# A change to a kernel

A Trainium2 kernel in Tile for eight cores. Each change is traced through the code before it is run; then its result is given, and at the end why.

## The inputs

From the reference program:

~~~python
kernel_name = 'mk_prb_d1_jaxref_r8_ab3586'
~~~

The reference program's inputs, by name, type and shape, before any split over the cores:

~~~text
L0_attn_input_seq_embs: bfloat16 [1, 2048, 256]
L0_attn_Wq: bfloat16 [256, 256]
L0_attn_Wk: bfloat16 [256, 256]
L0_attn_Wv: bfloat16 [256, 256]
L0_ffn_w_ln1: bfloat16 [256]
L0_ffn_wq: bfloat16 [256, 256]
L0_ffn_bq: bfloat16 [256]
L0_ffn_wk: bfloat16 [256, 256]
L0_ffn_bk: bfloat16 [256]
L0_ffn_wv: bfloat16 [256, 256]
L0_ffn_bv: bfloat16 [256]
L0_ffn_wo: bfloat16 [256, 256]
L0_ffn_w_ln2: bfloat16 [256]
L0_ffn_w_router: bfloat16 [256, 8]
L0_ffn_w_gate_e: bfloat16 [8, 256, 176]
L0_ffn_w_up_e: bfloat16 [8, 256, 176]
L0_ffn_w_down_e: bfloat16 [8, 176, 256]
L0_ffn_w_sh_gate: bfloat16 [256, 704]
L0_ffn_w_sh_up: bfloat16 [256, 704]
L0_ffn_w_sh_down: bfloat16 [704, 256]
L0_ffn_w_sh_eg: bfloat16 [256, 1]
~~~

## The kernel

This version passes the check below.

~~~python
import contextlib
import numpy as np
import ml_dtypes
import concourse.bass as bass
from concourse.kernels.custom_comms.mesh import tile_mesh_allgather_device
from concourse import mybir
F32 = mybir.dt.float32
BF = mybir.dt.bfloat16
FH = mybir.dt.float16
I32 = mybir.dt.int32
A = mybir.AluOpType
ACT = mybir.ActivationFunctionType
AX = mybir.AxisListType
ET = mybir.EngineType
RG = [list(range(8))]
EB = 82.0
L_LO, L_HI = 1.5e-34, 1e37
def input_shard_spec():
    return {}
def _consts():
    inv = 1.0 / 1000000.0 ** (np.arange(0, 16, 2, dtype=np.float64) / 16)
    ang = np.arange(2048, dtype=np.float64)[:, None] * inv[None, :]
    ang = np.concatenate([ang, ang], 1)
    cos, sin = np.cos(ang), np.sin(ang)
    sgn = np.where(np.arange(16) < 8, -1.0, 1.0)[None, :]
    rt = np.concatenate([cos * 0.25, sin * sgn * 0.25, cos, sin * sgn], 1)
    mA = np.zeros((16, 16))
    for dp in range(16):
        for h in range(16):
            if h < 15 - dp:
                mA[dp, h] = -30000.0
    sel9 = np.zeros((9, 17 * 128))
    for c in range(2112):
        sel9[min(c // 176, 8), c] = 1
    ks = np.zeros((128, 132))
    ks[0, [0, 64]] = 1.0
    ks[1, [32, 96]] = 1.0
    ks[:, 128] = 1.002 / 2
    ks[:, 129] = 1.0
    ks[[0, 32, 64, 96], 129] = 0.0
    ks[0:2, 0:128] *= 1.006 / 4
    return dict(
        ks=np.concatenate([np.eye(128), ks], 1).astype(np.float32),
        rt=rt.astype(np.float16),
        ident=np.eye(128).astype(np.float16),
        identb=np.eye(128).astype(ml_dtypes.bfloat16),
        mA=np.tile(mA.reshape(1, 256), (128, 1)).astype(np.float16),
        sel9=sel9.astype(np.float16),
    )
def kernel(tc, ins, outs):
    nc = tc.nc
    out = outs[0]
    I = {k.replace("L0_ffn_", "").replace("L0_attn_", "a_"): v[tuple([slice(None)] * len(v.shape))] for k, v in ins.items()}
    x = I["a_input_seq_embs"]
    C = {k: nc.inline_tensor(v, name="cst_" + k) for k, v in _consts().items()}
    V, S, G, T, SP = nc.vector, nc.scalar, nc.gpsimd, nc.tensor, nc.sync
    with contextlib.ExitStack() as st:
        st.enter_context(tc.block(schedule_with_timeline_sim=True))
        sb = st.enter_context(tc.sbuf_pool(name="sb", bufs=1))
        wk = st.enter_context(tc.sbuf_pool(name="wk", bufs=2))
        pp = st.enter_context(tc.sbuf_pool(name="pp", bufs=6))
        ps_s = st.enter_context(tc.psum_pool(name="ps_s", bufs=3))
        ps_a = st.enter_context(tc.psum_pool(name="ps_a", bufs=1))
        ps_m = st.enter_context(tc.psum_pool(name="ps_m", bufs=1))
        def t_(shape, dt, name, pool=sb, **k):
            return pool.tile(shape, dt, name=name, **k)
        def psm(dt=F32, n=512):
            return ps_m.tile([128, n], dt, name="m", tag="m")
        def pss(dt=F32, n=512):
            return ps_s.tile([128, 2, n], dt, name="s", tag="s")
        avb = ps_a.tile([128, 512], F32, name="avb")
        av = avb[:, 0:256]
        pid = SP.partition_id()
        xo = t_([128, 2, 256], BF, "xo")
        rt = t_([128, 2, 64], FH, "rt")
        xv = x[0].rearrange("(t n) c -> n t c", t=2)
        SP.dma_start(out=xo[:], in_=xv[bass.ds(pid * 128, 128)])
        rv = C["rt"][:, :].rearrange("(t n) c -> n t c", t=2)
        SP.dma_start(out=rt[:], in_=rv[bass.ds(pid * 128, 128)])
        wst = t_([128, 2, 768], BF, "wst")
        bia = t_([128, 512], BF, "bia")
        def ldw(i, n):
            S.dma_start(out=wst[:, :, 256 * i:256 * i + 256], in_=I[n].rearrange("(t p) c -> p t c", p=128))
        idt = t_([128, 128], FH, "idt")
        S.dma_start(out=idt[:], in_=C["ident"][:, :])
        identh = idt[:]
        wln1 = t_([128, 2], BF, "wln1")
        S.dma_start(out=wln1[:], in_=I["w_ln1"].rearrange("(t p) -> p t", p=128))
        ldw(0, "wq")
        ldw(1, "wk")
        ldw(2, "wv")
        mskA = t_([128, 256], FH, "mskA")
        maskA = mskA[:]
        kst = t_([128, 260], F32, "kst")
        identf, ksel, ksel1 = kst[:, 0:128], kst[0:2, 128:256], kst[:, 257:258]
        S.dma_start(out=kst[:], in_=C["ks"][:, :])
        for i, n in enumerate(["bq", "bk"]):
            SP.dma_start(out=bia[:, 256 * i:256 * i + 256], in_=I[n].unsqueeze(0).to_broadcast([128, 256]))
        identb = t_([128, 128], BF, "identb")
        SP.dma_start(out=identb[:], in_=C["identb"][:, :])
        wA = t_([128, 3, 2, 256], BF, "wA")
        for i, n in enumerate(["a_Wq", "a_Wk", "a_Wv"]):
            SP.dma_start(out=wA[:, i, :, :], in_=I[n].rearrange("(t p) c -> p t c", p=128))
        SP.dma_start(out=mskA[:], in_=C["mA"][:, :])
        wo = t_([128, 2, 256], BF, "wo")
        SP.dma_start(out=wo[:], in_=I["wo"].rearrange("(s p) c -> p s c", p=128))
        wln2 = t_([128, 2], BF, "wln2")
        SP.dma_start(out=wln2[:], in_=I["w_ln2"].rearrange("(t p) -> p t", p=128))
        wr = t_([128, 2, 9], BF, "wr")
        SP.dma_start(out=wr[:, :, 0:8], in_=I["w_router"].rearrange("(t p) e -> p t e", p=128))
        SP.dma_start(out=wr[:, :, 8:9], in_=I["w_sh_eg"].rearrange("(t p) e -> p t e", p=128))
        wrh = t_([128, 2, 9], BF, "wrh")
        G.tensor_scalar(wrh[:], wr[:], 0.5, None, A.mult)
        bvT = t_([128, 2], BF, "bvT")
        SP.dma_start(out=bvT[:], in_=I["bv"].rearrange("(t p) -> p t", p=128))
        sel9 = t_([9, 17 * 128], FH, "sel9")
        SP.dma_start(out=sel9[:], in_=C["sel9"][:, :])
        qa = [t_([128, 1024], FH, f"qa{t}") for t in range(2)]
        ka = [t_([128, 1024], FH, f"ka{t}") for t in range(2)]
        qf = [t_([128, 1024], FH, f"qf{t}") for t in range(2)]
        vext = [t_([128, 8, 64], BF, f"vext{t}") for t in range(2)]
        vsend = [t_([128, 8, 2, 32], BF, f"vsend{t}") for t in range(2)]
        qkp = [t_([128, 8, 2, 2, 32], FH, f"qkp{t}") for t in range(2)]
        eb = t_([128, 1], F32, "eb")
        for t in range(2):
            V.memset(qkp[t][:], 0.0)
            V.memset(qkp[t][:, :, 1, :, 0:1], -1.0)
            G.memset(vsend[t][:, :, :, 16:32], 0.0)
            G.memset(vsend[t][:, :, :, 16:17], 1.0)
        kbm = [t_([2, 16], F32, f"kbm{t}") for t in range(2)]
        kmat = [t_([128, 8], F32, f"kmat{t}") for t in range(2)]
        kpad = t_([128, 2, 272], FH, "kpad")
        vpad = t_([128, 2, 272], FH, "vpad")
        G.memset(kpad[:], 0.0)
        G.memset(vpad[:], 0.0)
        def rsqrt(y, v, shape, pool):
            V.tensor_scalar(y.bitcast(I32), v.bitcast(I32), -0.5, 1597463007.0, A.mult, A.add)
            a = pool.tile(shape, F32, name="rsa", tag="rsa")
            for _ in range(2):
                V.tensor_tensor(out=a[:], in0=v, in1=y, op=A.mult)
                V.scalar_tensor_tensor(out=a[:], in0=a[:], scalar=-0.5, in1=y, op0=A.mult, op1=A.mult)
                V.scalar_tensor_tensor(out=y, in0=a[:], scalar=1.5, in1=y, op0=A.add, op1=A.mult)
        pwr = t_([128, 1], F32, "pwr")
        G.memset(pwr[:], -0.5)
        s6 = t_([128, 2, 6], F32, "s6")
        mv = t_([128, 2, 2], F32, "mv")
        xc = t_([128, 2, 256], FH, "xc")
        vs = t_([128, 2, 2], F32, "vs")
        sd = t_([128, 2, 2], F32, "sd")
        rr = t_([128, 2, 2], F32, "rr")
        for t in range(2):
            V.bn_stats(s6[:, t, :], xo[:, t, :])
            V.bn_aggr(mv[:, t, :], s6[:, t, :])
            V.tensor_scalar(xc[:, t, :], xo[:, t, :], mv[:, t, 0:1], None, A.subtract)
            V.tensor_scalar(vs[:, t, 0:1], mv[:, t, 1:2], 1.0 + 1e-6, 1e-11, A.mult, A.add)
            V.tensor_scalar(vs[:, t, 1:2], mv[:, t, 1:2], 1e-5, None, A.add)
            S.activation(sd[:, t, :], vs[:, t, :], ACT.Sqrt)
            V.reciprocal(rr[:, t, :], sd[:, t, :])
        w1f = t_([128, 2], F32, "w1f")
        V.tensor_copy(w1f[:], wln1[:])
        w2f = t_([128, 2], F32, "w2f")
        G.tensor_copy(w2f[:], wln2[:])
        hT = t_([128, 2, 2, 128], FH, "hT")
        def project(t):
            pt = pss(FH, 1024)
            for kt in range(2):
                T.transpose(pt[:, kt, 0:128], xc[:, t, 128 * kt:128 * kt + 128], identh)
            for kt in range(2):
                V.tensor_scalar(hT[:, t, kt, :], pt[:, kt, 0:128], w1f[:, kt:kt + 1], None, A.mult)
            pj = pss()
            for x_ in (1, 0):
                for kt in range(2):
                    T.matmul(pj[:, x_, 0:256], lhsT=hT[:, t, kt, :], rhs=wst[:, kt, 256 * x_:256 * x_ + 256],
                             start=kt == 0, stop=kt == 1)
            pv = psm()
            for kt in range(2):
                T.matmul(pv[:, 0:256], lhsT=hT[:, t, kt, :], rhs=wst[:, kt, 512:768], start=kt == 0, stop=kt == 1)
            qk = wk.tile([128, 2, 16, 16], FH, name="qk")
            rtv = rt[:, t, :].rearrange("p (x s e) -> p x s e", x=2, s=2)
            t1 = wk.tile([128, 2, 16, 16], FH, name="t1")
            t2 = wk.tile([128, 2, 16, 16], FH, name="t2")
            sqs = wk.tile([128, 2, 16, 16], F32, name="sqs")
            n2 = wk.tile([128, 2, 16], F32, name="n2")
            for x_ in (1, 0):
                V.scalar_tensor_tensor(out=qk[:, x_].rearrange("p h d -> p (h d)"), in0=pj[:, x_, 0:256], scalar=rr[:, t, 0:1],
                                       in1=bia[:, 256 * x_:256 * x_ + 256], op0=A.mult, op1=A.add)
                S.activation(sqs[:, x_].rearrange("p h d -> p (h d)"), qk[:, x_].rearrange("p h d -> p (h d)"), ACT.Square)
                for hf in range(2):
                    (V, G)[x_].tensor_tensor(out=t2[:, x_, :, 8 * hf:8 * hf + 8], in0=qk[:, x_, :, 8 - 8 * hf:16 - 8 * hf],
                                             in1=rtv[:, x_, 1, 8 * hf:8 * hf + 8].unsqueeze(1).to_broadcast([128, 16, 8]),
                                             op=A.mult)
            V.tensor_tensor(out=t1[:], in0=qk[:], in1=rtv[:, :, 0, :].unsqueeze(2).to_broadcast([128, 2, 16, 16]), op=A.mult)
            kn = wk.tile([128, 16], F32, name="kn")
            qn = qkp[t][:, :, 0, :, 0]
            if t == 0:
                V.tensor_reduce(n2[:, 1, :], sqs[:, 1], axis=AX.X, op=A.add)
                S.activation(kn[:], n2[:, 1, :], ACT.Sqrt)
                V.tensor_reduce(n2[:, 0, :], sqs[:, 0], axis=AX.X, op=A.add)
                S.activation(qn, n2[:, 0, :].rearrange("p (s e) -> p s e", e=2), ACT.Sqrt)
            else:
                for x_ in (1, 0):
                    V.tensor_reduce(n2[:, x_, :], sqs[:, x_], axis=AX.X, op=A.add)
                ny = wk.tile([128, 2, 16], F32, name="ny")
                G.tensor_scalar(ny[:].bitcast(I32), n2[:].bitcast(I32), 0.5, 532487669.0, A.mult, A.add)
                nr = wk.tile([128, 2, 16], F32, name="nr")
                V.reciprocal(nr[:], ny[:])
                G.tensor_tensor(out=nr[:], in0=n2[:], in1=nr[:], op=A.mult)
                G.tensor_tensor(out=ny[:], in0=ny[:], in1=nr[:], op=A.add)
                G.tensor_scalar(kn[:], ny[:, 1, :], 0.5, None, A.mult)
                G.tensor_scalar(qn, ny[:, 0, :].rearrange("p (s e) -> p s e", e=2), 0.5, None, A.mult)
            S.activation(vsend[t][:, :, :, 0:16], pv[:, 0:256].rearrange("p (s h d) -> p s h d", s=8, h=2), ACT.Copy,
                         scale=rr[:, t, 0:1])
            if t == 0:
                warm = t_([128, 1], F32, "warm")
                S.activation(warm[:], n2[:, 0, 0:1], ACT.Exp, scale=0.0)
                V.tensor_scalar(eb[:], warm[:], EB, None, A.mult)
            for x_ in range(2):
                V.tensor_tensor(out=qkp[t][:, :, x_, :, 1:17],
                                in0=t1[:, x_].rearrange("p (s e) d -> p s e d", e=2),
                                in1=t2[:, x_].rearrange("p (s e) d -> p s e d", e=2), op=A.add)
            yield
            kT = pss()[:, 0, :]
            T.transpose(kT[0:16, 0:128], kn[:], identf)
            kmx = wk.tile([16, 1], F32, name="kmx")
            V.tensor_reduce(kmx[:], kT[0:16, 0:128], axis=AX.X, op=A.max)
            pq = psm(FH, 1024)
            for i in range(8):
                T.transpose(pq[:, 128 * i:128 * i + 128], qkp[t][:, i].rearrange("p x e d -> p (x e d)"), identh)
            qkT = t_([128, 8, 128], FH, f"qkT{t}")
            S.activation(qkT[:, 0:4, :].rearrange("p i n -> p (i n)"), pq[:, 0:512], ACT.Copy)
            V.tensor_copy(qkT[:, 4:8, :].rearrange("p i n -> p (i n)"), pq[:, 512:1024])
            with tc.collective(replica_groups=RG, shared_outs=[kbm[t][:, 0:8], qa[t][0:64, :], ka[t][0:64, :], vext[t][:]],
                               sems=3) as cc:
                s0, s1, s2 = cc.sems
                n0 = cc.remote_dma_broadcast_einops(kbm[t][:, 0:8].rearrange("e (r n) -> e r n", n=1), kmx[:], remote_sem=s0,
                                                    rearrange="R (S e) n -> S e R n")
                n = 0
                for x_ in range(2):
                    n += cc.remote_dma_broadcast_einops((qa, ka)[x_][t][0:64, :].rearrange("p (r n) -> p r n", r=8),
                                                        qkT[64 * x_:64 * x_ + 64], remote_sem=s1, rearrange="R p S n -> S p R n")
                n2_ = cc.remote_dma_broadcast_einops(vext[t][:], vsend[t][:].rearrange("p s h f -> p s (h f)"),
                                                     remote_sem=s2, rearrange="R p S f -> S p R f")
                cc.wait_inc(s0, n0, acquire=[kbm[t][:, 0:8]])
                cc.wait_inc(s1, n, acquire=[qa[t][0:64, :], ka[t][0:64, :]])
                cc.wait_inc(s2, n2_, acquire=[vext[t][:]])
            yield
        def shifts(t):
            V.tensor_tensor_scan(kbm[t][:, 8:16], kbm[t][:, 0:8], kbm[t][:, 0:8], kbm[0][:, 15:16] if t else 0.0, A.max, A.max)
            pk = pss()[:, 0, :]
            T.matmul(pk[:, 0:8], lhsT=ksel, rhs=kbm[t][:, 8:16], start=True, stop=True)
            S.activation(kmat[t][:], pk[:, 0:8], ACT.Identity, bias=ksel1)
        wg = t_([128, 2, 2112], BF, "wg")
        wu = t_([128, 2, 2112], BF, "wu")
        wd = t_([128, 17, 256], BF, "wd")
        def load_experts(part):
            def gate(*regions):
                if part:
                    for r_ in regions:
                        G.tensor_copy(r_, vext[part - 1][0:r_.shape[0], 0, 0:1])
            def routed(w, n, kt):
                gate(w[:, kt, 0:1])
                SP.dma_start(out=w[:, kt, 0:1408].rearrange("p (e i) -> p e i", e=8),
                             in_=I[n][:, 128 * kt:128 * kt + 128, :].rearrange("e p i -> p e i"))
            def shared(w, n):
                gate(w[:, 0, 1408:1409])
                SP.dma_start(out=w[:, :, 1408:2112], in_=I[n].rearrange("(t p) i -> p t i", p=128))
            if part == 0:
                routed(wg, "w_gate_e", 0)
                shared(wg, "w_sh_gate")
            elif part == 1:
                routed(wg, "w_gate_e", 1)
                shared(wu, "w_sh_up")
            else:
                routed(wu, "w_up_e", 0)
                routed(wu, "w_up_e", 1)
                gate(wd[:, 0, 0:1], wd[:, 11, 0:1], wd[0:64, 16, 0:1])
                SP.dma_start(out=wd[:, 0:11, :], in_=I["w_down_e"].rearrange("e i h -> (e i) h").rearrange("(t p) h -> p t h", p=128))
                SP.dma_start(out=wd[:, 11:16, :], in_=I["w_sh_down"][0:640, :].rearrange("(t p) h -> p t h", p=128))
                SP.dma_start(out=wd[0:64, 16, :], in_=I["w_sh_down"][640:704, :])
        load_experts(0)
        def prep(c):
            t, lc = c // 2, 512 * (c % 2)
            for b in range(4 * (c % 2), 4 * (c % 2) + 4):
                o, i_, k_ = qf[t][0:64, 128 * b:128 * b + 128], qa[t][0:64, 128 * b:128 * b + 128], kmat[t][0:64, b:b + 1]
                if c == 0 and b < 2:
                    S.activation(o, i_, ACT.Copy, scale=k_)
                else:
                    V.tensor_scalar(o, i_, k_, None, A.mult)
            if c:
                SP.dma_start(out=qf[t][64:128, lc:lc + 512], in_=qf[t][0:64, lc:lc + 512])
            if c % 2 == 0:
                SP.dma_start(out=ka[t][64:128, :], in_=ka[t][0:64, :])
        pcap = t_([128, 128], BF, "pcap")
        G.memset(pcap[:], 3.0e38)
        G.affine_select(out=pcap[:], in_=pcap[:], pattern=[[1, 128]], compare_op=A.is_ge, fill=0.0, base=0,
                        channel_multiplier=-1)
        csend = [t_([128, 8, 2, 32], F32, f"csend{t}") for t in range(2)]
        crecv = [t_([128, 16, 32], F32, f"crecv{t}") for t in range(2)]
        ptiles = {}
        last_p = [None]
        def scores(c, kb, s=None, mask=False):
            t, lc = c // 2, 512 * (c % 2)
            w0 = max(0, kb - 4 * c) * 128
            s = pss() if s is None else s
            for h in range(2):
                g = 32 * (h + 2 * (kb % 2 if 4 * c + kb >= 8 else 0))
                m = mask and kb >= 4 * c
                for a, b in ((w0 + 128, 512), (w0, w0 + 128)) if m else ((w0, 512),):
                    if a < b:
                        T.matmul(s[:, h, a:b], lhsT=ka[kb // 8][g:g + 32, 128 * (kb % 8):128 * (kb % 8) + 128],
                                 rhs=qf[t][g:g + 32, lc + a:lc + b], start=True, stop=not (m and a == w0),
                                 tile_position=(g, 0))
                if m:
                    T.matmul(s[:, h, w0:w0 + 128], lhsT=cmask[:], rhs=identh, start=False, stop=True)
            return s
        def expo(c, kb, s, p=None):
            w0 = max(0, kb - 4 * c) * 128
            p = pp.tile([128, 2, 512], BF, name="p") if p is None else p
            S.activation(p[:, :, w0:512], s[:, :, w0:512], ACT.Exp, bias=eb[:])
            if kb >= 4 * c:
                V.tensor_tensor(out=p[:, :, w0:w0 + 128], in0=p[:, :, w0:w0 + 128],
                                in1=pcap[:].unsqueeze(1).to_broadcast([128, 2, 128]), op=A.min)
            ptiles[c, kb] = p
            last_p[0] = p
        def avm(c, kb):
            b0 = max(0, kb - 4 * c)
            p = ptiles.pop((c, kb))
            for h in range(2):
                for j in range(4):
                    T.matmul(av[32 * j:32 * j + 32, 128 * h + 32 * b0:128 * h + 128].rearrange("p (b i) -> p b i", i=32),
                             lhsT=vext[kb // 8][:, kb % 8, 32 * h:32 * h + 32],
                             rhs=p[:, h, :].rearrange("k (b j i) -> k j b i", j=4, i=32)[:, j, b0:, :],
                             start=kb == 0 and h == 0, stop=kb == 4 * c + 3 and h == 1, tile_position=(0, 32 * j))
            if kb == 4 * c + 3:
                for h in range(2):
                    V.transpose(csend[c // 2][:, 4 * (c % 2):4 * (c % 2) + 4, h, :],
                                av[:, 128 * h:128 * h + 128].rearrange("p (b e) -> p b e", e=32))
        def exchange(t):
            with tc.collective(replica_groups=RG, shared_outs=[crecv[t][:]], sems=1) as cc:
                (rs,) = cc.sems
                n = cc.remote_dma_broadcast_einops(crecv[t][:].rearrange("p (r h) f -> p r (h f)", h=2),
                                                   csend[t][:].rearrange("p s h f -> p s (h f)"),
                                                   remote_sem=rs, rearrange="R p S f -> S p R f")
                cc.wait_inc(rs, n, acquire=[crecv[t][:]])
        cmask = t_([128, 128], FH, "cmask")
        G.memset(cmask[:], 0.0)
        G.affine_select(out=cmask[:], in_=cmask[:], pattern=[[-1, 128]], compare_op=A.is_ge, fill=-60000.0, base=0,
                        channel_multiplier=1)
        onef = t_([128, 1], F32, "onef")
        G.memset(onef[:], 1.0)
        def guard():
            ge = t_([128, 2, 16], F32, "ge")
            for t in range(2):
                lv = csend[t][:].rearrange("p s h f -> p (s h) f")[:, :, 16]
                G.tensor_scalar(ge[:, t, :], lv, L_LO, None, A.is_ge)
                V.scalar_tensor_tensor(out=ge[:, t, :], in0=lv, scalar=L_HI, in1=ge[:, t, :], op0=A.is_le, op1=A.mult)
            okc = t_([128, 1], F32, "okc")
            V.tensor_reduce(okc[:], ge[:].rearrange("p t s -> p (t s)"), axis=AX.X, op=A.min)
            pc = psm()
            T.matmul(pc[0:1, 0:1], lhsT=okc[:], rhs=onef[:], start=True, stop=True)
            mine = t_([1, 1], F32, "mine")
            V.tensor_copy(mine[:], pc[0:1, 0:1])
            every = t_([1, 8], F32, "every")
            tile_mesh_allgather_device(tc, every[:].rearrange("p (r n) -> p r n", n=1), mine[:], "R p n -> S p R n",
                                       replica_groups=RG)
            low = t_([1, 1], F32, "low")
            V.tensor_reduce(low[:], every[:], axis=AX.X, op=A.min)
            flag = t_([1, 1], I32, "flag")
            V.tensor_scalar(flag[:], low[:], 127.5, None, A.is_lt)
            return flag
        def true_max():
            qz = [t_([64, 1024], FH, f"qz{t}") for t in range(2)]
            mt = t_([128, 16, 4, 32], FH, "mt")
            V.memset(mt[:], 0.0)
            V.memset(eb[:], 0.0)
            dup = t_([64, 128], FH, "dup")
            for i in range(2):
                V.tensor_copy(dup[:, 64 * i:64 * i + 64], idt[0:64, 0:64])
            for t in range(2):
                V.tensor_scalar(qz[t][:], qa[t][0:64, :], ksel1[0:64], None, A.mult)
            for b in range(16):
                t, q0 = b // 8, 128 * (b % 8)
                mm = wk.tile([128, 2, 4], F32, name="mm")
                for h in range(2):
                    for seg in range(b // 4 + 1):
                        nb = min(4, b + 1 - 4 * seg)
                        s = pss()
                        diag = 4 * seg + nb - 1 == b
                        T.matmul(s[:, 0, 0:128 * nb], lhsT=qz[t][32 * h:32 * h + 32, q0:q0 + 128],
                                 rhs=ka[seg // 2][32 * h:32 * h + 32, 512 * (seg % 2):512 * (seg % 2) + 128 * nb],
                                 start=True, stop=not diag, tile_position=(32 * h, 0))
                        if diag:
                            T.matmul(s[:, 0, 128 * nb - 128:128 * nb], lhsT=identh, rhs=cmask[:], start=False, stop=True)
                        V.tensor_reduce(mm[:, h, seg:seg + 1], s[:, 0, 0:128 * nb], axis=AX.X, op=A.max)
                    for g in (h, h + 2):
                        V.tensor_reduce(mt[:, b, g, 0:1], mm[:, h, 0:b // 4 + 1], axis=AX.X, op=A.max)
                s = pss()
                T.matmul(s[:, 0, 0:128], lhsT=dup[:], rhs=qz[t][:, q0:q0 + 128], start=True, stop=False)
                T.matmul(s[:, 0, 0:128], lhsT=mt[:, b, :, :].rearrange("p g e -> p (g e)"), rhs=identh, start=False, stop=True)
                V.tensor_copy(qf[t][:, q0:q0 + 128], s[:, 0, 0:128])
        def redo():
            true_max()
            for c, kb in units:
                expo(c, kb, scores(c, kb, mask=True))
                avm(c, kb)
            for t in range(2):
                exchange(t)
                for _ in tail(t, t == 1):
                    pass
        xn = t_([128, 2, 256], F32, "xn")
        xnb = t_([128, 2, 256], FH, "xnb")
        xnT = t_([128, 2, 2, 128], FH, "xnT")
        waT = t_([128, 2, 3, 256], BF, "waT")
        base = t_([128, 2, 256], F32, "base")
        bx = t_([128, 2, 256], F32, "bx")
        xnv = t_([128, 2, 256], F32, "xnv")
        bvr = t_([128, 2, 128], BF, "bvr")
        G.tensor_copy(bvr[:], bvT[:].unsqueeze(2).to_broadcast([128, 2, 128]))
        qA = [t_([128, 256], FH, f"qA{t}") for t in range(2)]
        def prepA():
            for t in range(2):
                V.tensor_scalar(xn[:, t, :], xo[:, t, :], mv[:, t, 0:1], rr[:, t, 1:2], A.subtract, A.mult)
                G.tensor_copy(xnb[:, t, :], xn[:, t, :])
            yield
            pw = pss(BF, 1024)
            for i in range(3):
                pwv = pw[:, i // 2, 512 * (i % 2):512 * (i % 2) + 512].rearrange("p (k o) -> p k o", k=2)
                for it in range(2):
                    for ot in range(2):
                        T.transpose(pwv[:, it, 128 * ot:128 * ot + 128], wA[:, i, ot, 128 * it:128 * it + 128], identb)
                S.activation(waT[:, :, i, :].rearrange("p k (d h) -> p k h d", d=16),
                             pwv.rearrange("p k (h d) -> p k h d", h=16), ACT.Copy)
            px = psm(FH, 1024)
            pxv = px[:, 0:512].rearrange("p (t k n) -> p t k n", t=2, k=2)
            for t in range(2):
                for kt in range(2):
                    T.transpose(pxv[:, t, kt, :], xnb[:, t, 128 * kt:128 * kt + 128], identh)
            V.tensor_copy(xnT[:], pxv)
            yield
            pa = pss()
            for i in range(3):
                o = pa[:, i // 2, 256 * (i % 2):256 * (i % 2) + 256]
                for it in range(2):
                    T.matmul(o, lhsT=xnT[:, 0, it, :], rhs=waT[:, it, i, :], start=it == 0, stop=it == 1)
                S.activation((qA[0][:], kpad[:, 0, 16:272], vpad[:, 0, 16:272])[i], o, ACT.Copy)
            yield
        def prepB():
            pb = psm()
            for kt in range(2):
                T.matmul(pb[:, 0:256], lhsT=bvr[:, kt, :], rhs=wo[:, kt, :], start=kt == 0, stop=kt == 1)
            V.tensor_tensor(out=xnv[:], in0=pb[:, 0:256].unsqueeze(1).to_broadcast([128, 2, 256]), in1=xn[:], op=A.add)
            yield
            for i in range(3):
                if i != 1:
                    pa = psm()
                o = pa[:, 256 * (i % 2):256 * (i % 2) + 256]
                for it in range(2):
                    T.matmul(o, lhsT=xnT[:, 1, it, :], rhs=waT[:, it, i, :], start=it == 0, stop=it == 1)
                V.tensor_copy((qA[1][:], kpad[:, 1, 16:272], vpad[:, 1, 16:272])[i], o)
                yield
        def win(tl, t, outer, inner, d0, nd):
            b = tl[:, t, :]
            return bass.AP(b.tensor, b.offset + 1 + d0 * outer, [b.ap[0], (outer, nd), (inner, 16), (1, 16)])
        def branchA(t, eng1, eng2):
            prod = t_([128, 16, 16, 16], FH, "prod", wk)
            hp = t_([128, 8, 16, 16], FH, "hp", wk)
            def products(mk, eng):
                for d0 in range(0, 16, 2):
                    eng.tensor_tensor(out=prod[:, d0:d0 + 2], in0=mk(d0)[0], in1=mk(d0)[1], op=A.mult)
                    if d0 >= 8 and d0 % 4 == 2:
                        V.tensor_tensor(out=hp[:, d0 - 10:d0 - 6], in0=prod[:, d0 - 10:d0 - 6], in1=prod[:, d0 - 2:d0 + 2], op=A.add)
                    if d0 % 4 == 2:
                        yield
            qv = qA[t][:].rearrange("p (d h) -> p d h", d=16)
            yield from products(lambda d0: (qv[:, d0:d0 + 2].unsqueeze(2).to_broadcast([128, 2, 16, 16]),
                                            win(kpad, t, 16, 1, d0, 2)), eng1)
            hf = hp[:].rearrange("p d a b -> p d (a b)")
            V.tensor_tensor(out=hf[:, 0:4], in0=hf[:, 0:4], in1=hf[:, 4:8], op=A.add)
            V.tensor_tensor(out=hf[:, 0:2], in0=hf[:, 0:2], in1=hf[:, 2:4], op=A.add)
            yield
            sA = wk.tile([128, 256], F32, name="sA")
            V.tensor_tensor(out=sA[:], in0=hf[:, 0], in1=hf[:, 1], op=A.add)
            V.tensor_tensor(out=sA[:], in0=sA[:], in1=maskA, op=A.add)
            mA = wk.tile([128, 16], F32, name="mA")
            pSv = sA[:].rearrange("p (e h) -> p e h", e=16)
            V.tensor_reduce(mA[:], pSv.rearrange("p e h -> p h e"), axis=AX.X, op=A.max)
            dA = wk.tile([128, 16, 16], F32, name="dA")
            V.tensor_tensor(out=dA[:], in0=pSv, in1=mA[:].unsqueeze(1).to_broadcast([128, 16, 16]), op=A.subtract)
            pA = wk.tile([128, 16, 16], FH, name="pA")
            if t:
                yield
            S.activation(pA[:], dA[:], ACT.Exp)
            yield
            lA = wk.tile([128, 16], F32, name="lA")
            V.tensor_reduce(lA[:], pA[:].rearrange("p e h -> p h e"), axis=AX.X, op=A.add)
            rA = wk.tile([128, 16], F32, name="rA")
            V.reciprocal(rA[:], lA[:])
            prod = t_([128, 16, 16, 16], FH, "prod", wk, tag="prod")
            hp = t_([128, 8, 16, 16], FH, "hp", wk, tag="hp")
            yield from products(lambda d0: (pA[:, d0:d0 + 2].unsqueeze(2).to_broadcast([128, 2, 16, 16]),
                                            win(vpad, t, 1, 16, d0, 2)), eng2)
            hf = hp[:].rearrange("p d a b -> p d (a b)")
            V.tensor_tensor(out=hf[:, 0:4], in0=hf[:, 0:4], in1=hf[:, 4:8], op=A.add)
            V.tensor_tensor(out=hf[:, 0:2], in0=hf[:, 0:2], in1=hf[:, 2:4], op=A.add)
            yield
            sO = wk.tile([128, 256], F32, name="sO")
            V.tensor_tensor(out=sO[:], in0=hf[:, 0], in1=hf[:, 1], op=A.add)
            oA = wk.tile([128, 256], F32, name="oA")
            V.tensor_tensor(out=oA[:].rearrange("p (h d) -> p h d", h=16), in0=sO[:].rearrange("p (d h) -> p h d", d=16),
                            in1=rA[:].unsqueeze(2).to_broadcast([128, 16, 16]), op=A.mult)
            G.tensor_tensor(out=bx[:, t, :], in0=oA[:], in1=xo[:, t, :], op=A.add)
            yield
        oall = [t_([128, 8, 256], BF, f"oall{t}") for t in range(2)]
        def tail(t, last):
            def psc(dt=F32, n=256):
                if not last:
                    return psm(dt, 512 if dt == F32 else 1024)[:, 0:n]
                return avb[:, 0:n] if dt == F32 else avb[:, 0:n // 2].bitcast(dt)
            rl = wk.tile([128, 16], F32, name="rl")
            V.reciprocal(rl[:], crecv[t][:, :, 16])
            cn = wk.tile([128, 256], FH, name="cn")
            V.tensor_tensor(out=cn[:].rearrange("p (h d) -> p h d", h=16), in0=crecv[t][:, :, 0:16],
                            in1=rl[:].unsqueeze(2).to_broadcast([128, 16, 16]), op=A.mult)
            yield
            pt = psc(FH)
            for kt in range(2):
                T.transpose(pt[:, 128 * kt:128 * kt + 128], cn[:, 128 * kt:128 * kt + 128], identh)
            cT = wk.tile([128, 2, 128], FH, name="cT")
            V.tensor_copy(cT[:].rearrange("p k n -> p (k n)"), pt[:, 0:256])
            yield
            po = psc()
            for kt in range(2):
                T.matmul(po[:, 0:256], lhsT=cT[:, kt, :], rhs=wo[:, kt, :], start=kt == 0, stop=kt == 1)
            x2 = wk.tile([128, 256], F32, name="x2")
            V.tensor_tensor(out=x2[:], in0=po[:, 0:256], in1=xnv[:, t, :], op=A.add)
            yield
            sq = wk.tile([128, 256], F32, name="sq")
            ss = wk.tile([128, 1], F32, name="ss")
            S.activation(sq[:], x2[:], ACT.Square, accum_out=ss[:])
            V.tensor_scalar(ss[:], ss[:], 1.0 / 256, 1e-6, A.mult, A.add)
            r2 = wk.tile([128, 1], F32, name="r2")
            if last:
                G.tensor_tensor(out=r2[:], in0=ss[:], in1=pwr[:], op=A.pow)
            else:
                rsqrt(r2[:], ss[:], [128, 1], wk)
            h2 = wk.tile([128, 256], FH, name="h2")
            V.tensor_scalar(h2[:], x2[:], r2[:], None, A.mult)
            yield
            ph = psc(FH)
            for kt in range(2):
                T.transpose(ph[:, 128 * kt:128 * kt + 128], h2[:, 128 * kt:128 * kt + 128], identh)
            h2T = wk.tile([128, 2, 128], FH, name="h2T")
            for kt in range(2):
                if last and kt:
                    S.activation(h2T[:, kt, :], ph[:, 128 * kt:128 * kt + 128], ACT.Copy, scale=w2f[:, kt:kt + 1])
                else:
                    V.tensor_scalar(h2T[:, kt, :], ph[:, 128 * kt:128 * kt + 128], w2f[:, kt:kt + 1], None, A.mult)
            yield
            pl = psc()
            for kt in range(2):
                T.matmul(pl[:, 0:9], lhsT=h2T[:, kt, :], rhs=wrh[:, kt, :], start=kt == 0, stop=kt == 1)
            yield
            t8 = wk.tile([128, 8], F32, name="t8")
            V.max(t8[:], pl[:, 0:8])
            ee = wk.tile([128, 8], F32, name="ee")
            es = wk.tile([128, 1], F32, name="es")
            th = wk.tile([128, 1], F32, name="th")
            top = wk.tile([128, 8], F32, name="top")
            cmh = wk.tile([128, 9], FH, name="cmh")
            if last:
                S.activation(ee[:], pl[:, 0:8], ACT.Tanh, bias=t8[:, 0:1], scale=-1.0)
                S.activation(th[:], pl[:, 8:9], ACT.Tanh)
                V.tensor_scalar(top[:], pl[:, 0:8], t8[:, 1:2], None, A.is_ge)
                V.tensor_scalar(ee[:], ee[:], 1.0, None, A.add)
                V.tensor_scalar(th[:], th[:], 0.5, 0.5, A.mult, A.add)
                V.reciprocal(ee[:], ee[:])
                V.tensor_reduce(es[:], ee[:], axis=AX.X, op=A.add)
                V.scalar_tensor_tensor(out=cmh[:, 0:8], in0=ee[:], scalar=-0.5, in1=top[:], op0=A.add, op1=A.mult)
                V.tensor_scalar(es[:], es[:], -4.0, None, A.add)
            else:
                nl1 = wk.tile([128, 1], F32, name="nl1")
                V.tensor_scalar(nl1[:], t8[:, 0:1], -2.0, None, A.mult)
                S.activation(th[:], pl[:, 8:9], ACT.Tanh)
                S.activation(ee[:], pl[:, 0:8], ACT.Exp, bias=nl1[:], scale=2.0, accum_out=es[:])
                V.tensor_scalar(top[:], pl[:, 0:8], t8[:, 1:2], None, A.is_ge)
                V.tensor_tensor(out=cmh[:, 0:8], in0=ee[:], in1=top[:], op=A.mult)
                V.tensor_scalar(th[:], th[:], 0.5, 0.5, A.mult, A.add)
            V.tensor_tensor(out=cmh[:, 8:9], in0=th[:], in1=es[:], op=A.mult)
            V.reciprocal(es[:], es[:])
            yield
            pc = psc(FH)
            T.transpose(pc[0:9, 0:128], cmh[:], identh)
            combT = wk.tile([9, 128], FH, name="combT")
            V.tensor_copy(combT[:], pc[0:9, 0:128])
            yield
            cbs = wk.tile([128, 17, 128], BF, name="cbs")
            act = wk.tile([128, 17, 128], BF, name="act")
            def cbs_group(i0, pb):
                n = min(4, 17 - i0)
                m = 128 if i0 < 16 else 64
                for i in range(n):
                    T.matmul(pb[0:m, 128 * i:128 * i + 128], lhsT=sel9[:, 128 * (i0 + i):128 * (i0 + i) + m], rhs=combT[:],
                             start=True, stop=True)
                o = cbs[0:m, i0:i0 + n, :].rearrange("p i n -> p (i n)")
                if last and i0 in (4, 12):
                    return pb[0:m, 0:128 * n]
                S.activation(o, pb[0:m, 0:128 * n], ACT.Copy)
                return o
            def gu_group(i0):
                n = min(4, 17 - i0)
                m = 128 if i0 < 16 else 64
                gu = pss()
                pg, pu = gu[:, 0, :], gu[:, 1, :]
                for p_, w in ((pg, wg), (pu, wu)):
                    for i in range(n):
                        for kt in range(2):
                            T.matmul(p_[0:m, 128 * i:128 * i + 128], lhsT=w[:, kt, 128 * (i0 + i):128 * (i0 + i) + m],
                                     rhs=h2T[:, kt, :], start=kt == 0, stop=kt == 1)
                nn = 128 * n
                tv = pp.tile([128, 512], BF, name="tv")
                tu = wk.tile([128, 512], BF, name="tu")
                S.activation(tu[0:m, 0:nn], pg[0:m, 0:nn], ACT.Silu)
                V.tensor_tensor(out=tv[0:m, 0:nn], in0=tu[0:m, 0:nn], in1=pu[0:m, 0:nn], op=A.mult)
                return tv, nn, m, n
            def act_group(i0, o, tv, nn, m, n):
                V.tensor_tensor(out=act[0:m, i0:i0 + n, :].rearrange("p i n -> p (i n)"), in0=tv[0:m, 0:nn], in1=o, op=A.mult)
            def down(i0):
                for it in range(i0, min(i0 + 4, 17)):
                    m = 128 if it < 16 else 64
                    T.matmul(py, lhsT=act[0:m, it, :], rhs=wd[0:m, it, :], start=it == 0, stop=it == 16)
            gs = range(0, 17, 4)
            if last:
                rs = []
                for i0 in gs:
                    rs.append(gu_group(i0))
                    yield
                py = avb[:, 256:512]
                sl = [pss() for _ in range(3)]
                os = [cbs_group(i0, sl[g // 2][:, g % 2, :]) for g, i0 in enumerate(gs)]
                for i0, o, r_ in zip(gs, os, rs):
                    act_group(i0, o, *r_)
                    if i0:
                        down(i0 - 4)
            else:
                os = []
                for i0 in gs:
                    os.append(cbs_group(i0, psm()))
                py = psm()[:, 0:256]
                for i0, o in zip(gs, os):
                    act_group(i0, o, *gu_group(i0))
                    if i0:
                        down(i0 - 4)
                    yield
            down(16)
            G.tensor_tensor(out=base[:, t, :], in0=bx[:, t, :], in1=x2[:], op=A.add)
            og = wk.tile([128, 256], BF, name="og")
            V.scalar_tensor_tensor(out=og[:], in0=py, scalar=es[:], in1=base[:, t, :], op0=A.mult, op1=A.add)
            yield
            tile_mesh_allgather_device(tc, oall[t][:], og[:], "R p f -> S p R f", replica_groups=RG, stream="out")
            SP.dma_start(out=out[0, 1024 * t:1024 * t + 1024, :].rearrange("(r p) f -> p r f", p=128), in_=oall[t][:])
            yield
        dm0 = t_([128, 1], F32, "dm0")
        G.memset(dm0[:], 0.0)
        units = [(c, kb) for c in range(4) for kb in range(4 * c + 4)]
        import itertools
        pA_ = prepA()
        fill1 = itertools.chain(branchA(0, G, G), branchA(1, V, V))
        pB_ = prepB()
        fill2 = tail(0, False)
        def pump(g, n):
            for _ in range(n):
                if next(g, 0) == 0:
                    break
        p0, p1 = project(0), project(1)
        next(p0)
        next(p0)
        next(pA_)
        next(p1)
        next(pA_)
        shifts(0)
        prep(0)
        next(pA_)
        prev = []
        for u in range(0, len(units), 2):
            pair = units[u:u + 2]
            c, kb = pair[0]
            ss = [scores(*k) for k in pair]
            for k, s in zip(pair, ss):
                expo(*k, s)
            for k in prev:
                avm(*k)
                if k == (1, 7):
                    exchange(0)
            prev = pair
            if (c, kb) == (0, 0):
                load_experts(1)
                prep(1)
                next(p1)
            if (c, kb) == (0, 2):
                shifts(1)
                prep(2)
                prep(3)
                load_experts(2)
            if c < 2:
                pump(pB_, 1)
            pump(fill1, 2 if c < 2 else 1)
            if c == 2 and kb >= 2:
                pump(fill2, 2 if kb >= 6 else 1)
        for k in prev:
            avm(*k)
        exchange(1)
        pump(fill1, 100)
        dm = t_([128, 1], F32, "dm")
        S.activation(dm[:], last_p[0][:, 0, 384:385], ACT.Silu)
        fill3 = tail(1, True)
        for i in range(8):
            pump(fill3, 1)
            pump(fill2, 1)
        pump(fill2, 100)
        flag = guard()
        pump(fill3, 100)
        fv = nc.values_load(flag[0:1, 0:1], engines=(ET.PE, ET.DVE, ET.Activation, ET.Pool, ET.SP), min_val=0, max_val=1)
        with tc.If(fv != 0):
            redo()
~~~

## The check

Each version is built for the chip and then run in the instruction-level simulator with its race detector on. The run must end, and the outputs must be finite and agree with the reference within bounds. A version can fail by a data race, a semaphore race, a deadlock, NaN or inf, wrong values, a read of memory that it has not written, or a refusal by the build. The simulator fills memory that was never written with NaN and refuses most reads of bytes that still belong to an earlier tile. Tile gives a tile its slot at its first write; tiles of one tag take their slots in the order in which the code first writes them, while other ready work may be reordered; a deadlock over slots is found when the kernel is built.

## Change 1, to the kernel above

~~~diff
--- before.py
+++ after.py
@@ -489,6 +489,7 @@
             pA = wk.tile([128, 16, 16], FH, name="pA")
             if t:
                 yield
+                yield
             S.activation(pA[:], dA[:], ACT.Exp)
             yield
             lA = wk.tile([128, 16], F32, name="lA")
@@ -684,6 +685,8 @@
         for u in range(0, len(units), 2):
             pair = units[u:u + 2]
             c, kb = pair[0]
+            if (c, kb) == (3, 4):
+                wt = psm()
             ss = [scores(*k) for k in pair]
             for k, s in zip(pair, ss):
                 expo(*k, s)
@@ -704,6 +707,9 @@
             if c < 2:
                 pump(pB_, 1)
             pump(fill1, 2 if c < 2 else 1)
+            if c == 3 and 4 <= kb <= 10:
+                for _ in range(2):
+                    T.matmul(wt[:], lhsT=identb[:], rhs=wd[:, 0:2, :].rearrange("p a b -> p (a b)"), start=True, stop=True)
             if c == 2 and kb >= 2:
                 pump(fill2, 2 if kb >= 6 else 1)
         for k in prev:
~~~

### Trace

1. Hunks in order.
 - Hunk 1: a second `yield` in `branchA` when t=1, between `pA = wk.tile(...)` and the Exp. It touches no buffer, only where later lines of `fill1` are emitted.
 - Hunk 2: `wt = psm()` at (3,4): a [128,512] F32 tile in pool `ps_m`, tag "m", bufs=1.
 - Hunk 3: at c=3, kb 4 to 10, two matmuls into `wt`, reading `identb` and `wd[:, 0:2, :]`.

2. Does the extra yield leave part of `fill1` unemitted? `products` yields at d0 = 2, 6, 10, 14, so 4 times. Branch 0 gives 4+1+1+4+1+1 = 12; branch 1 gave 13 and now gives 14, 26 in all. Pumps: c=0 and 1 have 2+4 pairs at 2 each, so 12; c=2 has 6 and c=3 has 8, so 14. The 26th pump, at (3,14), reaches the yield after `G.tensor_tensor(out=bx[:, t, :]...)`. `pump(fill1, 100)` then exhausts the generator, ahead of `tail(1, True)`, which reads `bx[:, 1]`. Nothing is lost.

3. Does the delay upset a slot? Branch 0 ends exactly at (1,6). Branch 1 takes its 6th yield at (2,10), the new one at (3,0), and emits its Exp at (3,2). `dA` is held one pair longer, and `pA` is first written one pair later. Their tags, like `sA`, `mA`, `prod` and `hp`, are used only by `branchA`, and each order of first writes within a tag is unchanged. The Exp still follows the write of `dA` and precedes the reads of `pA`.

4. Is `wt` bound before use? `units` has 4, 8, 12 and 16 entries per c, all even, so pairs begin at even kb and (3,4) is a pair head. The matmuls run at kb = 4, 6, 8, 10: eight writes, the first in the trip that makes `wt`.

5. Who holds the single "m" slot when `wt` is first written? `prepB` has four yields and gets six pumps during c<2, so it is finished. `fill2` is pumped at (2,2) 1, (2,4) 1, (2,6) 2, (2,8) 2, (2,10) 2: eight. The yields of `tail(0, False)` come after cn, cT, x2, h2, h2T, the pl matmuls, `V.reciprocal(es[:], es[:])`, and combT. The eighth stops just after `V.tensor_copy(combT[:], pc[0:9, 0:128])`, the last reader of that `pc`. So no "m" tile has a read still to be emitted. Seven pumps would have given the same answer, since `pl` is last read before the seventh yield.

6. Can waiting for that slot close a cycle? The first write of `wt` waits for combT, which rests on `exchange(0)`, which needs `csend[0]` from c=0 and 1 on every core. All those instructions precede `wt` in the code and none reads it. PE may stall, but the wait points backwards only.

7. Is the slot freed afterwards? `fill2` is not pumped in c=3. Its next "m" write is `cbs_group(i0, psm())`, after the loop, and guard's `pc` comes later still. The last access of `wt` is at (3,10), so the slot is released by then. `wt` has no reader, so its release depends only on PE writes.

8. PSUM hazards: `ps_s` takes 3 × 2 banks, `ps_a` 1, `ps_m` 1, which is eight; `wt` reuses the last. Its `start=True` clears has_written bits only in its own bank; the Trainium skill's PSUM page confines that clear to the bank holding the output, so the open `av` accumulation in `avb` survives. The eight writes overwrite one another and, by the TensorE page, matmuls complete in program order. The following K=9 matmul of `cbs_group` starts at row group 0, inside the full array that `wt` uses, and is not a disjoint row tile. The earlier VectorE read of `pc` is ordered by the slot release.

9. Operands: `identb` is BF [128,128]; `wd[:, 0:2, :]` is BF, contiguous, 512 columns per partition; the output is 512 fp32, exactly one bank. Dtypes match and the start partition is 0.

10. Are those `wd` bytes written? `load_experts(2)` at (0,2) fills `wd[:, 0:11, :]` from 8 × 176 = 1408 = 11 × 128 rows, on all 128 partitions. The unfilled part, partitions 64 to 127 of index 16, is not read. The tracked read after the DMA write makes the matmul wait for the load. The load's own gate needs `vext[1]`, which scores of c=2 onward already imply. `identb` is loaded at the start.

11. Do the values reach an output? `wt` is never read, and `wd` and `identb` are only read. The `redo` path makes fresh "m" tiles after guard.

12. Weighing: the riskiest new access is the first write of `wt` into the only "m" slot. It is closed by the combT copy having been emitted before `fill2` pauses, with the next "m" write coming after the loop. No fault was found; the forecast is a pass.

Verdict before the run: it passes the check (chance of passing: 93 in 100).

### Result

The version passed the check.

## Why change 1 passed

A near version read memory that it had not written, or went out of bounds:

~~~text
concourse.bass_interp.WorkerFailure: Worker process crashed during simulation: 1 (exit code 1), 2 (exit code 1), 3 (exit code 1), 4 (exit code 1), 5 (exit code 1), 6 (exit code 1), 7 (exit code 1), 8 (exit code 1)
Worker 1 raised RuntimeError: Attempt to read data for sbuf tensor qf0_158 (id: 26) accessed memory that's partially uninitialized
(The other workers' errors are in this exception's `raised`, and on stderr.)
~~~

From that version to this one:

~~~diff
--- before.py
+++ after.py
@@ -490,4 +490,5 @@
             if t:
                 yield
+                yield
             S.activation(pA[:], dA[:], ACT.Exp)
             yield
@@ -709,5 +710,5 @@
             if c == 3 and 4 <= kb <= 10:
                 for _ in range(2):
-                    T.matmul(wt[:], lhsT=identh, rhs=qf[0][:, 0:512], start=True, stop=True)
+                    T.matmul(wt[:], lhsT=identb[:], rhs=wd[:, 0:2, :].rearrange("p a b -> p (a b)"), start=True, stop=True)
             if c == 2 and kb >= 2:
                 pump(fill2, 2 if kb >= 6 else 1)
~~~

The riskiest place is the moving operand of the added matmuls: `wt` is discarded, yet every byte the matmul streams must already be written. Here that is `wd[:, 0:2, :]`. `load_experts(2)`, called at (0,2), fills `wd[:, 0:11, :]` by DMA from 8 × 176 = 1408 = 11 × 128 rows, on all 128 partitions. The matmuls start at (3,4), and Tile orders the tracked read behind that write.

The near version streamed `qf[0][:, 0:512]`, and its message names `qf0_158` as "partially uninitialized". `prep` writes partitions 0 to 63 of `qf`. The copy to partitions 64 to 127 stands under `if c:`, so `prep(0)` omits it and `prep(1)` covers only columns 512 to 1023. Thus `qf[0][64:128, 0:512]` is unwritten in the loop; `true_max` would fill it, but only in `redo`, later. The original kernel is safe because `scores` at c=0 has `4 * c + kb` at most 3, giving g of 0 or 32.

The rule is the checker's, stated in the message. The other risk, the single "m" slot, is safe: eight `fill2` pumps end after the combT copy, and the next "m" write is `cbs_group(i0, psm())` after the loop.

On a chip. No chip run of this version is shown, and a pass in the simulator leaves that open.

The trace in hindsight. The forecast was right. Step 10 decided it, by tracing `wd` to its DMA; step 5 closes the slot risk, and its eight pumps recount correctly, as do the 26 yields and 26 pumps of step 2. One aside in step 10 is false: "vext[1], which scores of c=2 onward already imply". `scores` reads `ka` and `qf`, never `vext`, and `vext[1]` arrives on its own count `s2`. Its first matmul reader is `avm(2,8)`, emitted in trip (2,10), still ahead of `wt`. The verdict does not need that aside, since the matmul waits for the load itself. The result settles that the build found no slot cycle and the detector reported no race in this run.

To carry over. When a matmul with a discarded result is added, check that every partition and column of its operands is written before it, including halves whose copy is conditional, such as the one under `if c:`.
